# A change to a kernel

A Trainium2 kernel in raw Bass. Each change is traced through the code before it is run; then its result is given, and at the end why.

## The inputs

From the reference program:

~~~python
kernel_name = 'mk_perceiver_d2_seqx_r8_18cf1c'
~~~

The reference program's inputs, by name, type and shape:

~~~text
x: float32 [1, 64, 256]
ctx_512: float32 [1, 6272, 64]
L0_xattn_Wq: float32 [256, 256]
L0_xattn_Wkv_expand: float32 [512, 64]
L0_xattn_Wout: float32 [256, 256]
L0_attn_gamma: float32 [256]
L0_attn_beta: float32 [256]
L0_attn_W_in: float32 [1024, 256]
L0_attn_W_out: float32 [256, 512]
L0_attn_dt: float32 [512]
L0_ffn_Wg: float32 [8, 256, 256]
L0_ffn_Wu: float32 [8, 256, 256]
L0_ffn_Wd: float32 [8, 256, 256]
L0_ffn_Ga: float32 [2, 256, 64]
L0_ffn_Gb: float32 [2, 64, 256]
L0_ffn_Ua: float32 [2, 256, 64]
L0_ffn_Ub: float32 [2, 64, 256]
L0_ffn_Da: float32 [2, 256, 64]
L0_ffn_Db: float32 [2, 64, 256]
L0_ffn_Wr: float32 [256, 8]
L0_ffn_temperature: float32 [1]
L1_xattn_Wq: float32 [2048, 256]
L1_xattn_w_kc_q: float32 [16, 128, 192]
L1_xattn_w_kc_kv: float32 [16, 128, 64]
L1_xattn_W_qr: float32 [16, 192, 64]
L1_xattn_W_kr: float32 [16, 64, 64]
L1_xattn_Wo: float32 [256, 2048]
L1_attn_W_attn: float32 [256, 768]
L1_attn_b_attn: float32 [768]
L1_attn_W_proj: float32 [256, 256]
L1_attn_b_proj: float32 [256]
L1_ffn_router_w: float32 [32, 256]
L1_ffn_w_gate: float32 [32, 256, 96]
L1_ffn_w_up: float32 [32, 256, 96]
L1_ffn_w_down: float32 [32, 96, 256]
~~~

## The kernel

This version passes the check below. Parts that the changes do not touch are left out, as marked.

~~~python
from contextlib import ExitStack
import math
import numpy as np
import concourse.bass as bass
from concourse import mybir
F32 = mybir.dt.float32
F32R = mybir.dt.float32r
ALU = mybir.AluOpType
ACT = mybir.ActivationFunctionType
AX = mybir.AxisListType.X
P = 128
S = 64
D = 256
DC = D // P
EPS = 1e-5
# ... lines 16 to 18 left out
C_E, C_F, C_R, C_LORA = 8, 256, 64, 2
# ... lines 20 to 22 left out
CTX, L = 6272, 64
NT = CTX // P
X_H, X_K, X_CQ, X_R = 16, 128, 192, 64
X_HALF = X_CQ // 2
E_HD, E_NH = 8, 32
F_E, F_K, F_I = 32, 8, 96
GRP = 2
GH = X_H // GRP
GQ = GH * S
# ... lines 32 to 37 stand in the diff
F_STEPS = F_E // 4
BANK = 512
C_ID, C_CAUS, C_ADDA, C_ADDE, C_PAR, C_BLKA, C_BLKE, C_ROPE, C_ONE, C_NH = (
    0, 128, 192, 256, 320, 322, 330, 346, 602, 666)
C_N = 672
# ... lines 43 to 63 left out
def rope(length, dim, each=2):
    inv = (1.0 / np.float32(10000.0) ** (np.arange(0, dim, 2, dtype=np.float32) / np.float32(dim)))
    f = np.arange(length, dtype=np.float32)[:, None] * inv.astype(np.float32)[None, :]
    return (np.repeat(np.sin(f), each, axis=-1).astype(np.float32),
# ... lines 68 to 76 stand in the diff
        width = (nc.sbuf_usable_end - base) // 4 - 16
        ctx.enter_context(nc.sbuf_tensor("arena", [P, width], F32))
        def at(name, col, shape, dtype=F32):
            assert col + math.prod(shape[1:]) <= width, name
            return nc.alloc_sbuf_tensor_at(name, shape, dtype, offset=base + 4 * col)
# ... lines 82 to 86 left out
        R6 = 32896
        R7 = 36096
        R8 = 42368
        R9 = 45952
        R10 = 49024
        VEC = R10 + C_N + 3 * D + 2 * P
        WORK = VEC + 512
        l0_gu = at("l0_gu", R1, [P, DC, C_E, 2 * C_F])
        l0_down = at("l0_down", R1 + 8192, [P, DC, C_E, D])
        qhk = at("qhk", R1, [P, X_H, S])
# ... lines 97 to 101 left out
        x_wq = at("x_wq", R2, [P, DC, X_H * X_K])
        x_kcq = at("x_kcq", R2 + 4096, [P, X_H, X_CQ])
        x_kckv = at("x_kckv", R2 + 7168, [P, X_H, L])
        l1_down = at("l1_down", R2, [F_I, F_E, D])
        x_wo = at("x_wo", R3, [P, X_H, D])
        att_a = dict(kbd=at("kbd_a", R4, [P, DC, 8, S]), sc=at("sc_a", R4 + 1024, [P, 8, S]),
                     pt=at("pt_a", R4 + 1536, [P, 4, P]))
        x_qk = at("x_qk", R4, [X_HALF, 2, X_H, L])
# ... lines 110 to 117 left out
        keys = at("keys", R5, [P, CTX], F32R)
        att_e = dict(kbd=at("kbd_e", R5, [P, DC, 16, S]), sc=at("sc_e", R5 + 2048, [P, 16, S]),
# ... lines 120 to 134 stand in the diff
        c_mid = at("c_mid", R8, [P, 4, C_F])
        c_midT = at("c_midT", R8 + 1024, [P, 4, 2, P])
        b_win = at("b_win", R9, [P, DC, 2 * B_INNER])
        b_wout = at("b_wout", R9 + 2048, [P, B_INNER // P, D])
# ... lines 139 to 149 stand in the diff
        nrm2 = at("nrm2", R10 + C_N + 2 * D, [S, D])
        xT = at("xT", R10 + C_N + 3 * D, [P, DC, 2, S])
        vec = at("vec", VEC, [P, 512])
# ... lines 153 to 158 stand in the diff
        ident = cst[:, C_ID:C_ID + P]
        rope_q = cst[0:X_HALF, C_ROPE:C_ROPE + 4 * S].rearrange("p (n s) -> p n s", n=4)
        used = [0]
        def cols(w, rows=P):
# ... lines 163 to 165 left out
        stats, mean_var, var_eps, rstd = cols(6, S), cols(2, S), cols(1, S), cols(1, S)
# ... lines 167 to 171 left out
        c_wr = columns[:, 4 * DC + 4:].rearrange("p (c e) -> p c e", c=DC)
        dt_e, dt_w = cols(4), cols(4)
        dt_min, dt_sum, dt_inv = cols(1), cols(1), cols(1)
        temp, temp_inv = cols(1), cols(1)
        inh, zone, dist, w_zone, fallback = cols(8), cols(8), cols(8), cols(8), cols(14)
# ... lines 177 to 180 left out
        ps = ctx.enter_context(nc.psum_tensor("ps", [P, 8 * BANK], F32))
        def bank(b, n=BANK, start=0, rows=slice(0, P)):
            return ps[rows, b * BANK + start:b * BANK + start + n]
        sems = {}
        def ev(name):
            if name not in sems:
                sems[name] = ctx.enter_context(nc.semaphore(name))
            return sems[name]
        def loaded(eng, name):
            eng.wait_ge(ev("ld_" + name), 16 * LOADS[name])
# ... lines 191 to 195 left out
        att = {
            "a": dict(att_a, hd=A_HD, nh=8, blk=C_BLKA, add=C_ADDA, scale=A_HD ** -0.5, wo=a_wo),
            "e": dict(att_e, hd=E_HD, nh=16, blk=C_BLKE, add=C_ADDE,
                      scale=float(np.float32(1.0) / np.sqrt(np.float32(E_HD))), wo=e_wp),
# ... lines 200 to 202 left out
        def _(sp):
            def load(name, dst, src):
                sp.dma_start(dst, src).then_inc(ev("ld_" + name), 16)
# ... lines 206 to 212 left out
            load("b", columns, dram["columns"])
            load("b", temp, dram["temp"].partition_broadcast(P))
# ... lines 215 to 236 stand in the diff
            load("fdown", l1_down[:, :, :], dram["f_down"])
            sp.wait_ge(ev("result"), 1)
            sp.dma_start(out, res[:, :]).then_inc(ev("stored"), 16)
            sp.wait_ge(ev("stored"), 16)
# ... lines 241 to 248 stand in the diff
            norm_scale("b2")
# ... lines 250 to 260 stand in the diff
                    turned[:, :, a:a + half].rearrange("p t (f e) -> p t f e", e=2),
                    ctx_sb[:, :, b:b + half].rearrange("p t (f e) -> p t f e", e=2),
                    sin[:, :, a // 2:a // 2 + half // 2].unsqueeze(3).broadcast_to([P, NT, half // 2, 2]),
                    ALU.mult).then_inc(ev("rope_sin"), 1)
            pool.wait_ge(ev("rope_cos"), 1)
            pool.wait_ge(ev("rope_sin"), 2)
            pool.tensor_tensor(kv[:, :, 0:half], kv[:, :, 0:half], turned[:, :, 0:half],
                               ALU.subtract).then_inc(ev("roped"), 1)
# ... lines 269 to 274 stand in the diff
        def _(act):
            def softmax_exp(t):
                sc = att[t]["sc"]
                act.wait_ge(ev(t + "_shifted"), 1)
                act.activation(sc[:, :, :], sc[:, :, :], ACT.Exp).then_inc(ev(t + "_exp"), 1)
            def probs_turned(t):
                pairs = att[t]["nh"] // 2
# ... lines 282 to 285 left out
            act.activation(dt_e, dt_col, ACT.Exp, bias=dt_min, scale=-1.0).then_inc(ev("dt_exp"), 1)
            act.activation(dt_row[:, :], dt_row[:, :], ACT.Exp, bias=dt_min, scale=-1.0,
                           accum_out=dt_sum).then_inc(ev("dt_exp"), 1)
            softmax_exp("a")
            act.preload_act_table(ACT.Sigmoid)
# ... lines 291 to 348 stand in the diff
                act.wait_ge(ev("weighted"), (g + 1) * NT)
                act.activation(ctx_un[:, g, :], bank(4 * g, GQ, rows=slice(0, L + 1)),
                               ACT.Copy).then_inc(ev("ctx_un"), 1)
# ... lines 352 to 363 left out
        @block.vector
        def _(dve):
# ... lines 366 to 378 stand in the diff
                nh, hd, kbd = a["nh"], a["hd"], a["kbd"]
                blk = cst[:, a["blk"]:a["blk"] + nh].unsqueeze(2).broadcast_to([P, nh, S])
# ... lines 381 to 417 left out
                link(dve, dve.tensor_tensor(sc[:, :, :], sc[:, :, :], mask(a["add"]), ALU.add))
# ... lines 419 to 431 left out
            def add_halves(done, count, b, last):
                dve.wait_ge(ev(done), count)
                link(dve, dve.tensor_tensor(res[:, :], bank(b, D, rows=slice(0, S)), res[:, :], ALU.add))
                ins = dve.tensor_tensor(res[:, :], bank(b, D, rows=slice(S, 2 * S)), res[:, :], ALU.add)
                if last:
                    ins.then_inc(ev("result"), 1)
                else:
                    link(dve, ins)
# ... lines 440 to 446 left out
            dve.tensor_reduce(dt_min, dt_row[:, :], AX, ALU.min).then_inc(ev("dt_min"), 1)
            dve.reciprocal(temp_inv, temp).then_inc(ev("temp_inv"), 1)
            softmax("a")
            dve.wait_ge(ev("dt_exp"), 2)
            link(dve, dve.reciprocal(dt_inv, dt_sum))
            link(dve, dve.tensor_scalar(dt_w, dt_e, dt_inv, None, ALU.mult))
# ... lines 453 to 459 stand in the diff
            for c in range(DC):
                dve.tensor_scalar(xT[:, c, 0, :], bank(0, S, c * S), gamma[:, c:c + 1], beta[:, c:c + 1],
                                  ALU.mult, ALU.add).then_inc(ev("b_xT"), 1)
# ... lines 463 to 471 left out
            dve.tensor_tensor(b_z[:, :, :], b_z[:, :, :], b_sig[:, 4:8, :], ALU.mult).then_inc(ev("b_gated"), 1)
            dve.wait_ge(ev("b_out"), 1)
            ins = dve.tensor_tensor(res[:, :], bank(0, D, rows=slice(0, S)), res[:, :], ALU.add)
            ins.then_inc(ev("b_done"), 1)
# ... lines 476 to 493 stand in the diff
            dve.scalar_tensor_tensor(dist, dist, -1.0, dist, ALU.mult, ALU.max).then_inc(ev("c_dist"), 1)
# ... lines 495 to 513 left out
            link(dve, dve.reciprocal(w_sum, w_sum))
# ... lines 515 to 538 stand in the diff
                dve.tensor_tensor(q_hi_sin[:, hs, :], hi, tab(2), ALU.mult).then_inc(ev("q_rot"), 1)
                dve.tensor_tensor(q_lo_sin[:, hs, :], lo, tab(3), ALU.mult).then_inc(ev("q_rot"), 1)
                dve.wait_ge(ev("q_rot"), 4 * (n + 1))
                dve.tensor_tensor(q_lo[:, hs, :], q_lo[:, hs, :], q_hi_sin[:, hs, :],
                                  ALU.subtract).then_inc(ev("q_roped"), 1)
                dve.tensor_tensor(q_hi[:, hs, :], q_hi[:, hs, :], q_lo_sin[:, hs, :],
                                  ALU.add).then_inc(ev("q_roped"), 1)
# ... lines 546 to 595 stand in the diff
                turn(NPASS - 1)
# ... lines 597 to 634 left out
            for u in range(F_STEPS):
                b = u % 2
                dve.wait_ge(ev("f_silu"), u + 1)
                for j in range(2):
                    dve.scalar_tensor_tensor(f_mid[:, b, j, :], f_mid[:, b, j, :], w_f[:, 2 * u + j:2 * u + j + 1],
                                             bank(2 + b, F_I, (2 * j + 1) * F_I), ALU.mult,
                                             ALU.mult).then_inc(ev("f_mid"), 1)
# ... lines 642 to 645 left out
                    "p (j q) -> p j q", j=2)).then_inc(ev("f_midT"), 1)
# ... lines 647 to 656 stand in the diff
                nh, hd, pt = a["nh"], a["hd"], a["pt"]
                pairs = nh // 2
# ... lines 659 to 693 left out
            ins.then_inc(ev("a_k_psum"), 1)
# ... lines 695 to 701 stand in the diff
                for d in range(DC):
                    ins = pe.matmul(bank(3, S, c * S), a_wq[:, d, c * P:(c + 1) * P], xT[:, d, 0, :],
# ... lines 704 to 710 stand in the diff
                for d in range(DC):
# ... lines 712 to 715 left out
            for e in range(B_INNER // P):
# ... lines 717 to 726 stand in the diff
                                        start=True, stop=True)
                    ins.then_inc(ev("lora_psum"), 1)
            for e in range(C_LORA):
                r = slice(e * C_R, (e + 1) * C_R)
# ... lines 731 to 804 stand in the diff
                if h % 8 == 7:
                    ins.then_inc(ev("qbig_psum"), 1)
            for h in range(X_H):
# ... lines 808 to 869 stand in the diff
            one = cst[L:L + 1, C_ONE:C_ONE + 1]
# ... lines 871 to 879 left out
            for g in range(GRP):
                pe.wait_ge(ev("ctx_n"), g + 1)
                for h in range(GH):
                    r = slice((h % 2) * S, (h % 2) * S + S)
# ... lines 884 to 890 stand in the diff
                for c in range(DC):
# ... lines 892 to 895 left out
            for d in range(DC):
                ins = pe.matmul(bank(2, D), xT[:, d, :, :].rearrange("p e s -> p (e s)"), e_w[:, d, 2 * D:3 * D],
# ... lines 898 to 904 stand in the diff
                ins = pe.matmul(bank(1, F_E), xT[:, d, :, :].rearrange("p e s -> p (e s)"), f_wr[:, d, :],
# ... lines 906 to 953 left out
    lora = np.stack([a["L0_ffn_Ga"].swapaxes(1, 2), a["L0_ffn_Gb"], a["L0_ffn_Ua"].swapaxes(1, 2),
                     a["L0_ffn_Ub"], a["L0_ffn_Da"].swapaxes(1, 2), a["L0_ffn_Db"]], 1)
# ... lines 956 to 989 left out
    dram = {k: nc.dram_tensor(k, v.shape, F32, kind="ExternalInput").ap() for k, v in data.items()}
# ... lines 991 to 994 left out
~~~

## The check

Each version is built for the chip and then run in the instruction-level simulator with its race detector on. The run must end, and the outputs must be finite and agree with the reference within bounds. A version can fail by a data race, a semaphore race, a deadlock, NaN or inf, wrong values, a read of memory that it has not written, or a refusal by the build. The simulator fills memory that was never written with NaN and refuses most reads of bytes that still belong to an earlier tile.

## Change 1, to the kernel above

~~~diff
--- before.py
+++ after.py
@@ -32,6 +32,8 @@
 QT = GQ // P
 BODY = 7
 NPASS = NT // BODY
+KEYS_FIRST = 8
+KGROUPS = -(-NT // 4)
 CHUNK = BODY * P
 HALF = CHUNK // 2
 HALVES = ((0, 4), (4, BODY))
@@ -68,9 +70,13 @@
             np.repeat(np.cos(f), each, axis=-1).astype(np.float32))
 SLOT = (0, 1, 2, 0, 1, 2, 1)
 SLOT_AGE = (4, 2, 4, 3, 3, 3, 2)
-MAX_AFTER = (1, 2, 4, 5)
+SPLIT = (0, 1, 2, 3, 0, 1, 2)
+SPLIT_AGE = (3, 3, 3, 7, 4, 4, 4)
+LAG = 2
+MAX_AFTER = (1, 1, 1, 1, 1, 1, 2)
+NORMS = ("a", "b", "b2", "c", "d", "e", "f")
 LOADS = dict(x=1, cst=1, actx=2, awkv=1, awq=1, awo=1, b=3, bw=2, lora=1, cgu=1, cdown=1, ctx=1,
-             rope=1, wr=2, wo=2, wq=2, fwr=1, ebias=2, ew=2, fgu=1, fdown=1)
+             rope=1, wr=2, wo=2, wq=1, kcq=1, fwr=1, ebias=2, ew=2, fgu=1, fdown=1)
 def build(nc, dram, out):
     with ExitStack() as ctx:
         base = -(-nc.sbuf_base // 64) * 64
@@ -120,15 +126,16 @@
                      pt=at("pt_e", R5 + 3072, [P, 8, P]))
         f_mid = at("f_mid", R5 + 4096, [P, 2, 2, F_I])
         f_midT = at("f_midT", R5 + 4480, [F_I, 2, 2, P])
-        kv = at("kv", R6, [P, NT, L + 1])
+        kv = at("kv", R6, [P, NT, L])
         ctx_sb = at("ctx_sb", R7, [P, NT, L])
         rope_sb = at("rope_sb", R7 + 3136, [P, 2, NT, L // 2])
         probs = at("probs", R7, [P, 3, GQ])
         st_hl = at("st_hl", R7 + 1536, [P, CHUNK], F32R)
         st_h1 = at("st_h1", R7 + 2432, [P, CHUNK], F32R)
-        st_kv = at("st_kv", R7 + 3328, [P, BODY, L + 1])
-        q_hh = at("q_hh", R7 + 3784, [P, X_H * S], F32R)
-        q_lm = at("q_lm", R7 + 4808, [P, X_H * S], F32R)
+        q_hh = at("q_hh", R7 + 3328, [P, X_H * S], F32R)
+        q_lm = at("q_lm", R7 + 4352, [P, X_H * S], F32R)
+        probs_h = at("probs_h", R7 + 5376, [P, 4, GQ], F32R)
+        probs_l = at("probs_l", R7 + 7424, [P, 4, GQ], F32R)
         x_wqr = at("x_wqr", R8, [P, X_H // 2, X_CQ])
         x_wkr = at("x_wkr", R8 + 1536, [P, X_H // 2, L])
         lora = at("lora", R8 + 2048, [P, 6, D])
@@ -139,11 +146,11 @@
         ctx_un = at("ctx_un", R9, [L + 1, GRP, GQ])
         ctx_n = at("ctx_n", R9 + 1024, [L, GRP, GQ])
         den_diag = at("den_diag", R9 + 2048, [P, QT, P])
-        key_max = at("key_max", R9 + 2560, [P, QT, NPASS])
-        q_max = at("q_max", R9 + 2592, [P, QT])
-        den_inv = at("den_inv", R9 + 2600, [P, GRP * QT])
-        f_wr = at("f_wr", R9 + 2608, [P, DC, F_E])
-        e_bv = at("e_bv", R9 + 2672, [P, D])
+        key_max = at("key_max", R9 + 2560, [P, QT, 2 * NPASS])
+        q_max = at("q_max", R9 + 2616, [P, QT])
+        den_inv = at("den_inv", R9 + 2624, [P, GRP * QT])
+        f_wr = at("f_wr", R9 + 2632, [P, DC, F_E])
+        e_bv = at("e_bv", R9 + 2696, [P, D])
         cst = at("cst", R10, [P, C_N])
         res = at("res", R10 + C_N, [S, D])
         nrm = at("nrm", R10 + C_N + D, [S, D])
@@ -153,6 +160,8 @@
         b_clip = at("b_clip", WORK, [P, 8, S])
         b_sig = at("b_sig", WORK + 512, [P, 8, S])
         b_z = at("b_z", WORK + 1024, [P, 4, S])
+        st_kvh = at("st_kvh", WORK, [P, BODY, L + 1], F32R)
+        st_kvl = at("st_kvl", WORK + 512, [P, BODY, L + 1], F32R)
         vbd = at("vbd", WORK + 1280, [P, D])
         oT = at("oT", WORK + 1536, [P, P])
         e_bp = at("e_bp", WORK + 1664, [S, D])
@@ -215,22 +224,23 @@
             load("awo", a_wo[:, :, :], dram["a_wo"])
             load("bw", b_win[:, :, :], dram["b_win"])
             load("bw", b_wout[:, :, :], dram["b_wout"])
-            load("lora", lora[:, :, :], dram["lora"])
-            load("cgu", l0_gu[:, :, :, :], dram["c_gu"])
-            load("cdown", l0_down[:, :, :, :], dram["c_down"])
             load("ctx", ctx_sb[:, :, :], dram["ctx"])
             load("rope", rope_sb[:, :, :, :], dram["rope"])
             load("wr", x_wqr[:, :, :], dram["x_wqr"])
             load("wr", x_wkr[:, :, :], dram["x_wkr"])
+            load("lora", lora[:, :, :], dram["lora"])
+            load("cgu", l0_gu[:, :, :, :], dram["c_gu"])
+            load("cdown", l0_down[:, :, :, :], dram["c_down"])
+            load("wq", x_wq[:, :, :], dram["x_wq"])
+            load("kcq", x_kcq[:, :, :], dram["x_kcq"])
             load("wo", x_kckv[:, :, :], dram["x_kckv"])
             load("wo", x_wo[:, :, :], dram["x_wo"])
-            load("wq", x_wq[:, :, :], dram["x_wq"])
-            load("wq", x_kcq[:, :, :], dram["x_kcq"])
             sp.wait_ge(ev("b_done"), 1)
             load("fwr", f_wr[:, :, :], dram["f_wr"])
             load("ebias", e_bv[:, :], dram["e_b"][2 * D:3 * D].partition_broadcast(P))
             load("ebias", e_bp[:, :], dram["e_bp"].partition_broadcast(S))
             sp.wait_ge(ev("q_low"), GRP)
+            sp.wait_ge(ev("wo_fold_psum"), X_H // 2)
             load("ew", e_w[:, :, :], dram["e_w"])
             load("ew", e_wp[:, :, :], dram["e_wp"])
             load("fgu", l1_gu[:, :, :, :], dram["f_gu"])
@@ -241,8 +251,8 @@
         @block.gpsimd
         def _(pool):
             def norm_scale(t):
-                pool.wait_ge(ev(t + "_var"), 1)
-                pool.tensor_tensor(rstd, var_eps, cst[0:S, C_NH:C_NH + 1], ALU.pow).then_inc(ev(t + "_rstd"), 1)
+                pool.wait_ge(ev("variance"), 1 + NORMS.index(t))
+                pool.tensor_tensor(rstd, var_eps, cst[0:S, C_NH:C_NH + 1], ALU.pow).then_inc(ev("rstd"), 1)
             loaded(pool, "cst")
             norm_scale("a")
             norm_scale("b")
@@ -250,11 +260,10 @@
             norm_scale("c")
             loaded(pool, "ctx")
             loaded(pool, "rope")
-            pool.memset(kv[:, :, L:L + 1], 1.0).then_inc(ev("kv_ones"), 1)
             half = L // 2
             pairs = ctx_sb[:, :, :].rearrange("p t (f e) -> p t f e", e=2)
             sin, cos = rope_sb[:, 0, :, :], rope_sb[:, 1, :, :]
-            pool.tensor_tensor(kv[:, :, 0:L].rearrange("p t (f e) -> p t f e", e=2), pairs,
+            pool.tensor_tensor(kv[:, :, :].rearrange("p t (f e) -> p t f e", e=2), pairs,
                                cos.unsqueeze(3).broadcast_to([P, NT, half, 2]), ALU.mult).then_inc(ev("rope_cos"), 1)
             for a, b in ((0, half), (half, 0)):
                 pool.tensor_tensor(
@@ -269,6 +278,27 @@
             pool.tensor_tensor(kv[:, :, half:L], kv[:, :, half:L], turned[:, :, half:L],
                                ALU.add).then_inc(ev("roped"), 1)
             norm_scale("d")
+            def stage_kv(g, i, half):
+                a, b = HALVES[half]
+                n = i * 2 + (g * 2 * NPASS + half)
+                src = kv[:, bass.ds(i * BODY + a, b - a), :] if not isinstance(i, int) else \
+                    kv[:, i * BODY + a:i * BODY + b, :]
+                free = i * BODY + (g * NT - (BODY - b))
+                if not isinstance(free, int) or free > 0:
+                    pool.wait_ge(ev("weighted"), free)
+                pool.tensor_copy(st_kvh[:, a:b, 0:L], src).then_inc(ev("kv_high"), 1)
+                pool.wait_ge(ev("kv_high"), n + 1)
+                pool.tensor_tensor(st_kvl[:, a:b, 0:L], src, st_kvh[:, a:b, 0:L].bitcast(F32),
+                                   ALU.subtract).then_inc(ev("kv_staged"), 1)
+            pool.wait_ge(ev("b_done"), 1)
+            pool.memset(st_kvh[:, :, L:L + 1].bitcast(F32), 1.0).then_inc(ev("kv_ones"), 1)
+            pool.memset(st_kvl[:, :, L:L + 1].bitcast(F32), 0.0).then_inc(ev("kv_ones"), 1)
+            for g in range(GRP):
+                for half in range(2):
+                    stage_kv(g, 0, half)
+                with pool.Fori(1, NPASS) as i:
+                    for half in range(2):
+                        stage_kv(g, i, half)
             norm_scale("e")
             norm_scale("f")
         @block.scalar
@@ -291,58 +321,64 @@
             probs_turned("a")
             act.wait_ge(ev("b_clipped"), 1)
             act.activation(b_sig[:, :, :], b_clip[:, :, :], ACT.Sigmoid).then_inc(ev("b_sigmoid"), 1)
-            act.wait_ge(ev("c_logits"), 1)
-            act.wait_ge(ev("temp_inv"), 1)
-            act.activation(inh, bank(1, C_E), ACT.Sigmoid, scale=temp_inv).then_inc(ev("c_inh"), 1)
-            act.preload_act_table(ACT.Exp)
             for n in range(4):
                 act.wait_ge(ev("qk_fold_psum"), n + 1)
                 act.activation(x_qk[:, n // 2, 8 * (n % 2):8 * (n % 2) + 8, :],
                                bank(2 + n, rows=slice(0, X_HALF)).rearrange("p (h d) -> p h d", h=8),
                                ACT.Copy).then_inc(ev("qk_fold"), 1)
+            act.wait_ge(ev("c_logits"), 1)
+            act.wait_ge(ev("temp_inv"), 1)
+            act.activation(inh, bank(1, C_E), ACT.Sigmoid, scale=temp_inv).then_inc(ev("c_inh"), 1)
+            act.preload_act_table(ACT.Exp)
             act.wait_ge(ev("c_dist"), 1)
             act.activation(w_zone, dist, ACT.Exp, scale=-1.0 / 0.1).then_inc(ev("c_exp"), 1)
             act.activation(fallback[:, 0:C_E], dist, ACT.Exp, scale=-1.0 / 0.3).then_inc(ev("c_exp"), 1)
             act.preload_act_table(ACT.Silu)
-            act.wait_ge(ev("qk_fold_psum"), 4)
             act.wait_ge(ev("lora_psum"), 8)
             for j in range(C_E // 2):
                 act.wait_ge(ev("c_gu"), j + 1)
                 act.activation(c_mid[:, j, :], bank(2 + j, C_F), ACT.Silu).then_inc(ev("c_silu"), 1)
             act.preload_act_table(ACT.Exp)
+            def keys_high(n):
+                w = min(4, NT - 4 * n) * P
+                act.wait_ge(ev("keysT"), n + 1)
+                act.activation(keys[0:L, n * BANK:n * BANK + w], bank(n % 2, w, rows=slice(0, L)),
+                               ACT.Copy).then_inc(ev("keys_high"), 1)
+            for n in range(2):
+                keys_high(n)
             for n in range(2):
                 act.wait_ge(ev("c_midT_psum"), n + 1)
                 act.activation(c_midT[:, 2 * n:2 * n + 2, :, :],
-                               bank(6 + n).rearrange("p (j f q) -> p j f q", j=2, f=2),
+                               bank(2 + n).rearrange("p (j f q) -> p j f q", j=2, f=2),
                                ACT.Copy).then_inc(ev("c_midT"), 1)
+            for n in range(2, KGROUPS):
+                keys_high(n)
+            for n in range(2):
+                act.wait_ge(ev("qhk_psum"), n + 1)
+                act.activation(qhk[:, 8 * n:8 * n + 8, :], bank(6 + n).rearrange("p (h s) -> p h s", h=8),
+                               ACT.Copy).then_inc(ev("qhk"), 1)
+            for g in range(GRP):
+                q, at_q = bank(2 + g, GQ, rows=slice(0, L)), slice(g * GQ, (g + 1) * GQ)
+                act.wait_ge(ev("q_psum"), g + 1)
+                act.activation(q_hh[0:L, at_q], q, ACT.Copy).then_inc(ev("q_high"), 1)
+                act.activation(q_hh[L:2 * L, at_q], q, ACT.Copy).then_inc(ev("q_high"), 1)
             for n in range(X_H // 2):
                 act.wait_ge(ev("wo_fold_psum"), n + 1)
                 act.activation(x_wo[0:L, 2 * n:2 * n + 2, :],
-                               bank(4 + n % 2, rows=slice(0, L)).rearrange("p (h d) -> p h d", h=2),
+                               bank(n % 2, rows=slice(0, L)).rearrange("p (h d) -> p h d", h=2),
                                ACT.Copy).then_inc(ev("wo_fold"), 1)
-            for n in range(-(-NT // 4)):
-                w = min(4, NT - 4 * n) * P
-                act.wait_ge(ev("keysT"), n + 1)
-                act.activation(keys[0:L, n * BANK:n * BANK + w], bank(6 + n % 2, w, rows=slice(0, L)),
-                               ACT.Copy).then_inc(ev("keys_high"), 1)
-            for n in range(2):
-                act.wait_ge(ev("qhk_psum"), n + 1)
-                act.activation(qhk[:, 8 * n:8 * n + 8, :], bank(1 + n).rearrange("p (h s) -> p h s", h=8),
-                               ACT.Copy).then_inc(ev("qhk"), 1)
-            for g in range(GRP):
-                q, at_q = bank(1 + g, GQ, rows=slice(0, L)), slice(g * GQ, (g + 1) * GQ)
-                act.wait_ge(ev("q_psum"), g + 1)
-                act.activation(q_hh[0:L, at_q], q, ACT.Copy).then_inc(ev("q_high"), 1)
-                act.activation(q_hh[L:2 * L, at_q], q, ACT.Copy).then_inc(ev("q_high"), 1)
             for g in range(GRP):
                 def exps(i):
                     for j in range(BODY):
                         t = i * BODY + (g * NT + j)
+                        scores = bank(1 + SLOT[j], GQ)
                         act.wait_ge(ev("scores"), t + 1)
+                        if not (isinstance(t, int) and t < SPLIT_AGE[j]):
+                            act.wait_ge(ev("weighted"), t + (1 - SPLIT_AGE[j]))
+                        act.activation(probs_h[:, SPLIT[j], :], scores, ACT.Exp).then_inc(ev("probs_high"), 1)
                         if not (isinstance(t, int) and t < SLOT_AGE[j]):
-                            act.wait_ge(ev("weighted"), t + (1 - SLOT_AGE[j]))
-                        act.activation(probs[:, SLOT[j], :], bank(1 + SLOT[j], GQ),
-                                       ACT.Exp).then_inc(ev("probs"), 1)
+                            act.wait_ge(ev("probs_low"), t + (1 - SLOT_AGE[j]))
+                        act.activation(probs[:, SLOT[j], :], scores, ACT.Exp).then_inc(ev("probs"), 1)
                 exps(0)
                 with act.Fori(1, NPASS) as i:
                     exps(i)
@@ -366,13 +402,13 @@
             def norm(t, src, dst):
                 link(dve, dve.bn_stats(stats, src))
                 link(dve, dve.bn_aggr(mean_var, stats))
-                dve.tensor_scalar(var_eps, mean_var[:, 1:2], EPS, None, ALU.add).then_inc(ev(t + "_var"), 1)
-                dve.wait_ge(ev(t + "_rstd"), 1)
+                dve.tensor_scalar(var_eps, mean_var[:, 1:2], EPS, None, ALU.add).then_inc(ev("variance"), 1)
+                dve.wait_ge(ev("rstd"), 1 + NORMS.index(t))
                 dve.tensor_scalar(dst, src, mean_var[:, 0:1], rstd, ALU.subtract,
-                                  ALU.mult).then_inc(ev(t + "_norm"), 1)
-            def turned_twice(t):
+                                  ALU.mult).then_inc(ev("norm"), 1)
+            def turned_twice(t, b=0):
                 dve.wait_ge(ev(t + "_xT_psum"), 1)
-                src = bank(0, 2 * S).rearrange("p (c s) -> p c s", c=DC).unsqueeze(2)
+                src = bank(b, 2 * S).rearrange("p (c s) -> p c s", c=DC).unsqueeze(2)
                 dve.tensor_copy(xT[:, :, :, :], src.broadcast_to([P, DC, 2, S])).then_inc(ev(t + "_xT"), 1)
             def head_blocks(t):
                 a = att[t]
@@ -453,7 +489,7 @@
             dve.wait_ge(ev("a_out"), 1)
             link(dve, dve.tensor_tensor(res[:, :], bank(2, D, rows=slice(0, S)), res[:, :], ALU.add))
             norm("b", res[:, :], nrm[:, :])
-            dve.wait_ge(ev("b_norm"), 1)
+            dve.wait_ge(ev("norm"), 1 + NORMS.index("b"))
             norm("b2", nrm[:, :], nrm2[:, :])
             link(dve, dve.tensor_tensor(res[:, :], res[:, :], nrm[:, :], ALU.add))
             dve.wait_ge(ev("b_xT_psum"), 1)
@@ -476,18 +512,6 @@
             dve.wait_ge(ev("b_done"), 1)
             norm("c", res[:, :], nrm[:, :])
             turned_twice("c")
-            loaded(dve, "cgu")
-            loaded(dve, "cdown")
-            for e in range(C_LORA):
-                for d in range(DC):
-                    dve.wait_ge(ev("lora_psum"), 1 + e * DC + d)
-                    dve.tensor_tensor(l0_gu[:, d, e, :], bank(2 + e * DC + d), l0_gu[:, d, e, :],
-                                      ALU.add).then_inc(ev("lora_in"), 1)
-            for e in range(C_LORA):
-                for d in range(DC):
-                    dve.wait_ge(ev("lora_psum"), 5 + e * DC + d)
-                    dve.tensor_tensor(l0_down[:, d, e, :], bank(6 + e, D, d * D), l0_down[:, d, e, :],
-                                      ALU.add).then_inc(ev("lora_in"), 1)
             dve.wait_ge(ev("c_inh"), 1)
             dve.tensor_scalar(zone, inh, GOLDEN_LOWER, None, ALU.is_ge).then_inc(ev("c_zone"), 1)
             link(dve, dve.tensor_scalar(dist, inh, GOLDEN_CENTER, None, ALU.subtract))
@@ -515,24 +539,40 @@
             for half in range(2):
                 r = slice(half * S, half * S + S)
                 link(dve, dve.tensor_scalar(w_c[r, :], w_zone.rearrange("p (j e) -> p e j", e=2)[r, half, :], w_sum[r, :], None, ALU.mult))
+            loaded(dve, "cgu")
+            for e in range(C_LORA):
+                for d in range(DC):
+                    dve.wait_ge(ev("lora_psum"), 1 + e * DC + d)
+                    dve.tensor_tensor(l0_gu[:, d, e, :], bank(2 + e * DC + d), l0_gu[:, d, e, :],
+                                      ALU.add).then_inc(ev("lora_in"), 1)
             for j in range(C_E // 2):
                 dve.wait_ge(ev("c_silu"), j + 1)
                 dve.scalar_tensor_tensor(c_mid[:, j, :], c_mid[:, j, :], w_c[:, j:j + 1], bank(2 + j, C_F, C_F),
                                          ALU.mult, ALU.mult).then_inc(ev("c_mid"), 1)
-            add_halves("c_sum", 1, 0, False)
-            norm("d", res[:, :], nrm[:, :])
-            for n in range(-(-NT // 4)):
+            def keys_low(n):
                 w = min(4, NT - 4 * n) * P
                 dve.wait_ge(ev("keys_high"), n + 1)
-                dve.tensor_tensor(keys[L:2 * L, n * BANK:n * BANK + w], bank(6 + n % 2, w, rows=slice(0, L)),
+                dve.tensor_tensor(keys[L:2 * L, n * BANK:n * BANK + w], bank(n % 2, w, rows=slice(0, L)),
                                   keys[0:L, n * BANK:n * BANK + w].bitcast(F32),
                                   ALU.subtract).then_inc(ev("keys_low"), 1)
-            turned_twice("d")
+            for n in range(KEYS_FIRST):
+                keys_low(n)
+            loaded(dve, "cdown")
+            for e in range(C_LORA):
+                for d in range(DC):
+                    dve.wait_ge(ev("lora_psum"), 5 + e * DC + d)
+                    dve.tensor_tensor(l0_down[:, d, e, :], bank(6 + e, D, d * D), l0_down[:, d, e, :],
+                                      ALU.add).then_inc(ev("lora_in"), 1)
+            add_halves("c_sum", 1, 4, False)
+            norm("d", res[:, :], nrm[:, :])
+            for n in range(KEYS_FIRST, KGROUPS):
+                keys_low(n)
+            turned_twice("d", 5)
             for n in range(2):
                 hs = slice(8 * n, 8 * n + 8)
                 def tab(k):
                     return rope_q[:, k, :].unsqueeze(1).broadcast_to([X_HALF, 8, S])
-                lo, hi = (bank(b + n, rows=slice(0, X_HALF)).rearrange("p (h s) -> p h s", h=8) for b in (3, 5))
+                lo, hi = (bank(b + n, rows=slice(0, X_HALF)).rearrange("p (h s) -> p h s", h=8) for b in (2, 4))
                 dve.wait_ge(ev("qbig_psum"), n + 1)
                 dve.tensor_tensor(q_lo[:, hs, :], lo, tab(0), ALU.mult).then_inc(ev("q_rot"), 1)
                 dve.tensor_tensor(q_hi[:, hs, :], hi, tab(1), ALU.mult).then_inc(ev("q_rot"), 1)
@@ -546,50 +586,56 @@
             for g in range(GRP):
                 at_q = slice(g * GQ, (g + 1) * GQ)
                 dve.wait_ge(ev("q_high"), 2 * (g + 1))
-                dve.tensor_tensor(q_lm[0:L, at_q], bank(1 + g, GQ, rows=slice(0, L)),
+                dve.tensor_tensor(q_lm[0:L, at_q], bank(2 + g, GQ, rows=slice(0, L)),
                                   q_hh[0:L, at_q].bitcast(F32), ALU.subtract).then_inc(ev("q_low"), 1)
             dve.memset(st_h1[L:L + 1, :].bitcast(F32), 1.0).then_inc(ev("st_ones"), 1)
             def stage(g, i, half):
                 a, b = HALVES[half]
                 src = bass.ds(i * CHUNK + a * P, (b - a) * P) if not isinstance(i, int) else \
                     slice(i * CHUNK + a * P, i * CHUNK + b * P)
-                kv_src = bass.ds(i * BODY + a, b - a) if not isinstance(i, int) else \
-                    slice(i * BODY + a, i * BODY + b)
                 free = i * BODY + (g * NT - (BODY - b))
                 if not isinstance(free, int) or free > 0:
-                    dve.wait_ge(ev("weighted"), free)
+                    dve.wait_ge(ev("scores"), free)
                 dve.tensor_copy(st_hl[:, a * P:b * P], keys[:, src].bitcast(F32)).then_inc(ev("staged"), 1)
                 dve.tensor_copy(st_h1[0:L, a * P:b * P], keys[0:L, src].bitcast(F32)).then_inc(ev("staged"), 1)
-                dve.tensor_copy(st_kv[:, a:b, :], kv[:, kv_src, :]).then_inc(ev("staged"), 1)
-            def maximum(g, i, j):
-                n = i * QT + (g * QT * NPASS + j)
-                two = ps[:, (4 + 2 * (j % 2)) * BANK:(6 + 2 * (j % 2)) * BANK].rearrange("p (b k) -> p b k", b=2)
-                dst = key_max[:, j, bass.ds(i, 1)] if not isinstance(i, int) else key_max[:, j, i:i + 1]
+            def maximum(g, i, m):
+                n = i * 2 * QT + (g * 2 * QT * NPASS + m)
+                j, k = m // 2, m % 2
+                dst = key_max[:, j, bass.ds(i * 2 + k, 1)] if not isinstance(i, int) else \
+                    key_max[:, j, 2 * i + k:2 * i + k + 1]
                 dve.wait_ge(ev("max_scores"), n + 1)
-                dve.tensor_reduce(dst, two[:, :, 0:HALF], mybir.AxisListType.XY, ALU.max).then_inc(ev("key_max"), 1)
+                dve.tensor_reduce(dst, bank(4 + m % 4, HALF), AX, ALU.max).then_inc(ev("key_max"), 1)
+            def low(g, i, j):
+                t = i * BODY + (g * NT + j)
+                dve.wait_ge(ev("probs"), t + 1)
+                dve.tensor_tensor(probs_l[:, SPLIT[j], :], probs[:, SLOT[j], :],
+                                  probs_h[:, SPLIT[j], :].bitcast(F32), ALU.subtract).then_inc(ev("probs_low"), 1)
             def shift(g):
-                dve.wait_ge(ev("key_max"), (g + 1) * QT * NPASS)
+                dve.wait_ge(ev("key_max"), (g + 1) * 2 * QT * NPASS)
                 dve.tensor_reduce(q_max[:, :], key_max[:, :, :], AX, ALU.max).then_inc(ev("q_max"), 1)
                 dve.wait_ge(ev("q_max_row"), g + 1)
                 dve.tensor_scalar(q_lm[L:L + 1, g * GQ:(g + 1) * GQ], bank(5, GQ, rows=slice(L, L + 1)), -1.0,
                                   None, ALU.mult).then_inc(ev("q_shift"), 1)
-            dve.wait_ge(ev("kv_ones"), 1)
-            dve.wait_ge(ev("roped"), 2)
-            for j in range(QT):
-                maximum(0, 0, j)
+            for m in range(2 * QT):
+                maximum(0, 0, m)
             with dve.Fori(1, NPASS) as i:
-                for j in range(QT):
-                    maximum(0, i, j)
+                for m in range(2 * QT):
+                    maximum(0, i, m)
             stage(0, 0, 0)
             shift(0)
             for g in range(GRP):
                 def turn(i):
-                    stage(g, i, 1)
-                    for j in range(QT):
-                        if j == QT - 1 and not (isinstance(i, int) and i == NPASS - 1):
+                    m = 0
+                    for j in range(BODY):
+                        if j == 1:
+                            stage(g, i, 1)
+                        if j == 5 and not (isinstance(i, int) and i == NPASS - 1):
                             stage(g, i + 1, 0)
+                        low(g, i, j)
                         if g + 1 < GRP:
-                            maximum(g + 1, i, j)
+                            for _ in range(MAX_AFTER[j]):
+                                maximum(g + 1, i, m)
+                                m += 1
                 turn(0)
                 with dve.Fori(1, NPASS - 1) as i:
                     turn(i)
@@ -647,10 +693,10 @@
             add_halves("f_down", F_STEPS, 0, True)
         @block.tensor
         def _(pe):
-            def turn_x(t, src, event):
-                pe.wait_ge(ev(event), 1)
+            def turn_x(t, src, norm, b=0):
+                pe.wait_ge(ev("norm"), 1 + NORMS.index(norm))
                 for c in range(DC):
-                    ins = pe.transpose(bank(0, S, c * S), src[:, c * P:(c + 1) * P], ident[0:S, 0:S])
+                    ins = pe.transpose(bank(b, S, c * S), src[:, c * P:(c + 1) * P], ident[0:S, 0:S])
                 ins.then_inc(ev(t + "_xT_psum"), 1)
             def small_attention(t):
                 a = att[t]
@@ -695,7 +741,7 @@
             pe.matmul(bank(2, D), a_ctx[:, :, :].rearrange("p e s -> p (e s)"), a_wkv[:, D:2 * D],
                       start=True, stop=True).then_inc(ev("a_v_psum"), 1)
             loaded(pe, "cst")
-            turn_x("a", nrm, "a_norm")
+            turn_x("a", nrm, "a")
             loaded(pe, "awq")
             pe.wait_ge(ev("a_xT"), 1)
             for c in range(DC):
@@ -704,7 +750,7 @@
                                     start=(d == 0), stop=(d == DC - 1))
             ins.then_inc(ev("a_q_psum"), 1)
             small_attention("a")
-            turn_x("b", nrm2, "b2_norm")
+            turn_x("b", nrm2, "b2")
             loaded(pe, "bw")
             pe.wait_ge(ev("b_xT"), DC)
             for e in range(2 * B_INNER // P):
@@ -717,10 +763,26 @@
                 ins = pe.matmul(bank(0, D, rows=slice(0, S)), b_z[:, e, :], b_wout[:, e, :],
                                 start=(e == 0), stop=(e == B_INNER // P - 1))
             ins.then_inc(ev("b_out"), 1)
+            loaded(pe, "wr")
+            for n in range(4):
+                half, hh = n // 2, n % 2
+                r = slice(hh * S, hh * S + S)
+                for h in range(8):
+                    ins = pe.matmul(bank(2 + n, L, h * L, rows=slice(0, X_HALF)),
+                                    x_wqr[r, h, half * X_HALF:(half + 1) * X_HALF], x_wkr[r, h, :],
+                                    start=True, stop=True)
+                ins.then_inc(ev("qk_fold_psum"), 1)
+            turn_x("c", nrm, "c")
+            pe.wait_ge(ev("c_xT"), 1)
+            for d in range(DC):
+                ins = pe.matmul(bank(1, C_E), xT[:, d, :, :].rearrange("p e s -> p (e s)"), c_wr[:, d, :],
+                                start=(d == 0), stop=(d == DC - 1))
+            ins.then_inc(ev("c_logits"), 1)
             loaded(pe, "lora")
             for e in range(C_LORA):
                 r = slice(e * C_R, (e + 1) * C_R)
                 for d in range(DC):
+                    pe.wait_ge(ev("qk_fold"), e * DC + d + 1)
                     for k in range(2):
                         ins = pe.matmul(bank(2 + e * DC + d, C_F, k * C_F),
                                         lora[r, 2 * k, d * P:(d + 1) * P], lora[r, 2 * k + 1, :],
@@ -731,74 +793,57 @@
                 for d in range(DC):
                     pe.matmul(bank(6 + e, D, d * D), lora[r, 4, d * P:(d + 1) * P], lora[r, 5, :],
                               start=True, stop=True).then_inc(ev("lora_psum"), 1)
-            turn_x("c", nrm, "c_norm")
-            pe.wait_ge(ev("c_xT"), 1)
-            for d in range(DC):
-                ins = pe.matmul(bank(1, C_E), xT[:, d, :, :].rearrange("p e s -> p (e s)"), c_wr[:, d, :],
-                                start=(d == 0), stop=(d == DC - 1))
-            ins.then_inc(ev("c_logits"), 1)
-            loaded(pe, "wr")
-            for n in range(4):
-                half, hh = n // 2, n % 2
-                r = slice(hh * S, hh * S + S)
-                pe.wait_ge(ev("lora_in"), n + 1)
-                for h in range(8):
-                    ins = pe.matmul(bank(2 + n, L, h * L, rows=slice(0, X_HALF)),
-                                    x_wqr[r, h, half * X_HALF:(half + 1) * X_HALF], x_wkr[r, h, :],
-                                    start=True, stop=True)
-                ins.then_inc(ev("qk_fold_psum"), 1)
-            pe.wait_ge(ev("lora_in"), 8)
+            pe.wait_ge(ev("lora_in"), 4)
             for j in range(C_E // 2):
-                pe.wait_ge(ev("qk_fold"), j + 1)
                 for d in range(DC):
                     for e in range(2):
                         ins = pe.matmul(bank(2 + j, rows=slice(e * S, e * S + S)), xT[:, d, 0, :],
                                         l0_gu[:, d, 2 * j + e, :], start=(d == 0), stop=(d == DC - 1))
                 ins.then_inc(ev("c_gu"), 1)
+            def turn_keys(n):
+                if n >= 2:
+                    pe.wait_ge(ev("keys_low"), n - 1)
+                for t in range(4 * n, min(4 * n + 4, NT)):
+                    ins = pe.transpose(bank(n % 2, P, (t % 4) * P, rows=slice(0, L)), kv[:, t, :], ident)
+                ins.then_inc(ev("keysT"), 1)
+            pe.wait_ge(ev("roped"), 2)
+            pe.wait_ge(ev("c_inh"), 1)
             for n in range(2):
+                turn_keys(n)
+            for n in range(2):
+                pe.wait_ge(ev("c_mid"), 2 * n + 2)
                 for j in range(2 * n, 2 * n + 2):
-                    pe.wait_ge(ev("c_mid"), j + 1)
                     for f in range(2):
-                        ins = pe.transpose(bank(6 + n, P, (j % 2) * 2 * P + f * P), c_mid[:, j, f * P:(f + 1) * P],
+                        ins = pe.transpose(bank(2 + n, P, (j % 2) * 2 * P + f * P), c_mid[:, j, f * P:(f + 1) * P],
                                            ident)
                 ins.then_inc(ev("c_midT_psum"), 1)
+            for n in range(2, KEYS_FIRST):
+                turn_keys(n)
+            pe.wait_ge(ev("lora_in"), 8)
             for j in range(C_E // 2):
                 pe.wait_ge(ev("c_midT"), j // 2 + 1)
                 for f in range(2):
                     for e in range(2):
-                        ins = pe.matmul(bank(0, D, rows=slice(e * S, e * S + S)), c_midT[:, j, f, e * S:e * S + S],
+                        ins = pe.matmul(bank(4, D, rows=slice(e * S, e * S + S)), c_midT[:, j, f, e * S:e * S + S],
                                         l0_down[:, f, 2 * j + e, :], start=(j + f == 0),
                                         stop=(j == C_E // 2 - 1 and f == 1))
             ins.then_inc(ev("c_sum"), 1)
-            loaded(pe, "wo")
-            for n in range(X_H // 2):
-                if n >= 2:
-                    pe.wait_ge(ev("wo_fold"), n - 1)
-                for h in range(2 * n, 2 * n + 2):
-                    ins = pe.matmul(bank(4 + n % 2, D, (h % 2) * D, rows=slice(0, L)), x_kckv[:, h, :],
-                                    x_wo[:, h, :], start=True, stop=True)
-                ins.then_inc(ev("wo_fold_psum"), 1)
-            pe.wait_ge(ev("roped"), 2)
-            for n in range(-(-NT // 4)):
-                if n >= 2:
-                    pe.wait_ge(ev("keys_low"), n - 1)
-                for t in range(4 * n, min(4 * n + 4, NT)):
-                    ins = pe.transpose(bank(6 + n % 2, P, (t % 4) * P, rows=slice(0, L)), kv[:, t, 0:L], ident)
-                ins.then_inc(ev("keysT"), 1)
-            turn_x("d", nrm, "d_norm")
+            for n in range(KEYS_FIRST, KGROUPS):
+                turn_keys(n)
+            turn_x("d", nrm, "d", 5)
             loaded(pe, "wq")
             pe.wait_ge(ev("d_xT"), 1)
             for h in range(X_H):
                 for d in range(DC):
-                    ins = pe.matmul(bank(1 + h // 8, S, (h % 8) * S), x_wq[:, d, h * X_K:(h + 1) * X_K],
+                    ins = pe.matmul(bank(6 + h // 8, S, (h % 8) * S), x_wq[:, d, h * X_K:(h + 1) * X_K],
                                     xT[:, d, 0, :], start=(d == 0), stop=(d == DC - 1))
                 if h % 8 == 7:
                     ins.then_inc(ev("qhk_psum"), 1)
-            pe.wait_ge(ev("keys_low"), -(-NT // 4))
+            loaded(pe, "kcq")
             for h in range(X_H):
                 if h % 8 == 0:
                     pe.wait_ge(ev("qhk"), h // 8 + 1)
-                for half, b in ((0, 3), (1, 5)):
+                for half, b in ((0, 2), (1, 4)):
                     ins = pe.matmul(bank(b + h // 8, S, (h % 8) * S, rows=slice(0, X_HALF)),
                                     x_kcq[:, h, half * X_HALF:(half + 1) * X_HALF], qhk[:, h, :],
                                     start=True, stop=True)
@@ -808,62 +853,83 @@
                 if h % 8 == 0:
                     pe.wait_ge(ev("q_roped"), 2 * (h // 8 + 1))
                 for half, q in ((0, q_lo), (1, q_hi)):
-                    ins = pe.matmul(bank(1 + h // 8, S, (h % 8) * S, rows=slice(0, L)), x_qk[:, half, h, :],
+                    ins = pe.matmul(bank(2 + h // 8, S, (h % 8) * S, rows=slice(0, L)), x_qk[:, half, h, :],
                                     q[:, h, :], start=(half == 0), stop=(half == 1))
                 if h % 8 == 7:
                     ins.then_inc(ev("q_psum"), 1)
-            def max_scores(g, i, j):
-                n = i * QT + (g * QT * NPASS + j)
-                if not isinstance(n, int) or n >= 2:
-                    pe.wait_ge(ev("key_max"), n - 1)
-                q = q_hh[:, g * GQ + j * P:g * GQ + (j + 1) * P]
-                for k in range(2):
-                    src = bass.ds(i * CHUNK + k * HALF, HALF) if not isinstance(i, int) else \
-                        slice(i * CHUNK + k * HALF, i * CHUNK + (k + 1) * HALF)
-                    ins = pe.matmul(bank(4 + 2 * (j % 2) + k, HALF), q, keys[:, src], start=True, stop=True)
-                ins.then_inc(ev("max_scores"), 1)
+            def max_scores(g, i, m):
+                n = i * 2 * QT + (g * 2 * QT * NPASS + m)
+                j, k = m // 2, m % 2
+                if not isinstance(n, int) or n >= 4:
+                    pe.wait_ge(ev("key_max"), n - 3)
+                src = bass.ds(i * CHUNK + k * HALF, HALF) if not isinstance(i, int) else \
+                    slice(i * CHUNK + k * HALF, i * CHUNK + (k + 1) * HALF)
+                pe.matmul(bank(4 + m % 4, HALF), q_hh[:, g * GQ + j * P:g * GQ + (j + 1) * P], keys[:, src],
+                          start=True, stop=True).then_inc(ev("max_scores"), 1)
             def max_row(g):
                 pe.wait_ge(ev("q_max"), g + 1)
                 for j in range(QT):
                     ins = pe.matmul(bank(5, P, j * P, rows=slice(L, L + 1)), q_max[:, j:j + 1], ident,
                                     start=True, stop=True)
                 ins.then_inc(ev("q_max_row"), 1)
-            pe.wait_ge(ev("q_high"), 2 * GRP)
-            for j in range(QT):
-                max_scores(0, 0, j)
+            pe.wait_ge(ev("keys_low"), KGROUPS)
+            pe.wait_ge(ev("q_high"), 2)
+            for m in range(4):
+                max_scores(0, 0, m)
+            loaded(pe, "wo")
+            for n in range(X_H // 2):
+                if n >= 2:
+                    pe.wait_ge(ev("wo_fold"), n - 1)
+                for h in range(2 * n, 2 * n + 2):
+                    ins = pe.matmul(bank(n % 2, D, (h % 2) * D, rows=slice(0, L)), x_kckv[:, h, :],
+                                    x_wo[:, h, :], start=True, stop=True)
+                ins.then_inc(ev("wo_fold_psum"), 1)
+                if n < 4:
+                    max_scores(0, 0, 4 + n)
             with pe.Fori(1, NPASS) as i:
-                for j in range(QT):
-                    max_scores(0, i, j)
+                for m in range(2 * QT):
+                    max_scores(0, i, m)
             max_row(0)
+            pe.wait_ge(ev("q_low"), GRP)
             for g in range(GRP):
                 at_q = slice(g * GQ, (g + 1) * GQ)
                 def weight(t, j, first, last):
-                    pe.wait_ge(ev("probs"), t + 1)
-                    pe.matmul(bank(4 * g, GQ, rows=slice(0, L + 1)), st_kv[:, j, :], probs[:, SLOT[j], :],
-                              start=first, stop=last).then_inc(ev("weighted"), 1)
+                    acc, p_h, p_l = bank(4 * g, GQ, rows=slice(0, L + 1)), probs_h[:, SPLIT[j], :], probs_l[:, SPLIT[j], :]
+                    pe.wait_ge(ev("probs_high"), t + 1)
+                    pe.matmul(acc, st_kvh[:, j, :], p_h, start=first, stop=False)
+                    pe.matmul(acc, st_kvl[:, j, :], p_h, start=False, stop=False)
+                    pe.wait_ge(ev("probs_low"), t + 1)
+                    pe.matmul(acc, st_kvh[:, j, :], p_l, start=False, stop=last).then_inc(ev("weighted"), 1)
                 def passes(i):
                     first = isinstance(i, int) and i == 0
+                    m = 0
                     for j in range(BODY):
                         t = i * BODY + (g * NT + j)
                         if j in (0, 4):
-                            pe.wait_ge(ev("staged"), i * 6 + (g * 6 * NPASS + (3 if j == 0 else 6)))
+                            pe.wait_ge(ev("staged"), i * 4 + (g * 4 * NPASS + (2 if j == 0 else 4)))
                         if not (isinstance(t, int) and t < SLOT_AGE[j]):
                             pe.wait_ge(ev("probs"), t + (1 - SLOT_AGE[j]))
                         sc = bank(1 + SLOT[j], GQ)
                         pe.matmul(sc, st_hl[:, j * P:(j + 1) * P], q_hh[:, at_q], start=True, stop=False)
                         pe.matmul(sc, st_h1[0:L + 1, j * P:(j + 1) * P], q_lm[0:L + 1, at_q], start=False,
                                   stop=True).then_inc(ev("scores"), 1)
-                        if not (first and j == 0):
-                            weight(t - 1, (j - 1) % BODY, first and j == 1, False)
-                        if g + 1 < GRP and j in MAX_AFTER:
-                            max_scores(g + 1, i, MAX_AFTER.index(j))
+                        if not (first and j < LAG):
+                            if (j - LAG) % BODY in (0, 4):
+                                pe.wait_ge(ev("kv_staged"), i * 2 + (g * 2 * NPASS + (1 if j == LAG else 2)))
+                            weight(t - LAG, (j - LAG) % BODY, first and j == LAG, False)
+                        if g + 1 < GRP:
+                            for _ in range(MAX_AFTER[j]):
+                                max_scores(g + 1, i, m)
+                                m += 1
                 pe.wait_ge(ev("q_shift"), g + 1)
                 if g == 0:
                     pe.wait_ge(ev("st_ones"), 1)
+                    pe.wait_ge(ev("kv_ones"), 2)
                 passes(0)
                 with pe.Fori(1, NPASS) as i:
                     passes(i)
-                weight((g + 1) * NT - 1, BODY - 1, False, True)
+                for j in range(BODY - LAG, BODY):
+                    weight(g * NT + NT - BODY + j, j, False, j == BODY - 1)
                 if g + 1 < GRP:
                     max_row(g + 1)
             pe.wait_ge(ev("ctx_un"), GRP)
@@ -884,7 +950,7 @@
                     ins = pe.matmul(bank(7, D, rows=r), ctx_n[:, g, h * S:(h + 1) * S], x_wo[0:L, g * GH + h, :],
                                     start=(g == 0 and h < 2), stop=(g == GRP - 1 and h >= GH - 2))
             ins.then_inc(ev("d_sum"), 1)
-            turn_x("e", nrm, "e_norm")
+            turn_x("e", nrm, "e")
             loaded(pe, "ew")
             pe.wait_ge(ev("e_xT"), 1)
             for name, b, col in (("q", 3, 0), ("k", 1, D)):
@@ -898,7 +964,7 @@
                                 start=(d == 0), stop=(d == DC - 1))
             ins.then_inc(ev("e_v_psum"), 1)
             small_attention("e")
-            turn_x("f", nrm, "f_norm")
+            turn_x("f", nrm, "f")
             loaded(pe, "fwr")
             pe.wait_ge(ev("f_xT"), 1)
             for d in range(DC):
~~~

### Trace

1. Diff in order.
 - Constants: KEYS_FIRST=8, KGROUPS=13, SPLIT/SPLIT_AGE, LAG=2, new MAX_AFTER, NORMS; `LOADS` splits kcq from wq.
 - Memory: kv loses its ones column; q_hh and q_lm move; probs_h and probs_l go at R7+5376 and R7+7424; key_max doubles and its neighbours shift; st_kvh and st_kvl go at WORK and WORK+512.
 - SP: loads reordered; wait on `wo_fold_psum` added before ew.
 - Pool: shared variance/rstd; stage_kv with kv_high, kv_staged, kv_ones.
 - ACT: qk_fold earlier, keys_high interleaved, wo_fold moved after q_high and into banks 0/1, two exps per tile.
 - DVE: shared norm semaphores, lora adds later, keys_low split, banks moved, `low` added, eight maxima per pass.
 - PE: qk fold before lora, keys in banks 0/1, c_midT in 2/3, c_sum in 4, d transpose in 5, qhk in 6/7, q in 2/3, wo fold in 0/1 among the max scores, three weight matmuls per tile.

2. Norm semaphores. DVE increments `variance`, then waits `rstd` at 1+index; Pool increments it in the same a, b, b2, c, d, e, f order. The b transpose waits `norm` >= 3, c waits 4, d waits 5. Each count has one producer and one meaning. Closed by `dve.wait_ge(ev("rstd"), 1 + NORMS.index(t))`.

3. Space. R8 = R7+6272. probs_h covers R7+5376..7424 and probs_l 7424..9472, which is R8+3200, below R9 = R8+3584. They cover the end of rope_sb, x_wqr, x_wkr, c_mid, c_midT and part of lora. Those were last read by Pool before `roped` and by the c-layer matmuls, all before q_psum on PE. key_max holds 4*14=56 columns, 2560..2616, meeting q_max exactly. st_kvh needs 455 of 512 columns and st_kvl ends at WORK+967, before b_z at +1024. Pool waits `b_done` before the memsets, after the b_clip and b_sig readers.

4. qk fold and lora. The qk fold writes banks 2..5 after the b_out matmuls, whose b_z operand is made after DVE evacuated a's PSUM there. Lora writes bank 2+n after `qk_fold` >= n+1. c_gu waits `lora_in` >= 4. Down-lora sits in banks 6/7 until `lora_in` 8; qhk uses them only after that wait. Clean.

5. Keys in banks 0/1. `pe.wait_ge(ev("c_inh"), 1)` covers bank 1's logits read and, through c_xT, bank 0. At n=2 PE waits `keys_low` >= 1, so bank 0 was read by ACT and DVE; at n=12 it waits 11, tile 10, same bank. The last group has w=128. Could the interleaving block? PE does keys 0,1, midT 0,1, keys 2..7; ACT does keys_high 0,1, c_midT 0,1, then 2..12; DVE does c_mid, keys_low 0..7, down lora, c_sum, norm d, 8..12. Each wait has a producer that is reachable. c_midT into banks 2/3 waits `c_mid` 2 then 4. c_sum in bank 4 follows c_mid 4. No cycle.

6. d layer. The transpose in bank 5 follows c_mid 4. qbig uses banks 2,3 (c_midT evacuated), 4 (c_sum read before norm d) and 5 (d_xT waited). q_psum in bank 2+h//8 waits `q_roped` 2 and 4, after the DVE reads. Max scores m=0..3 write banks 4..7: 4/5 are free by q_roped 4, 6/7 by `qhk` 2. `q_high` >= 2 covers all 512 columns of group 0. For n>=4 the wait `key_max` >= n-3 covers index n-4, same bank.

7. wo fold. PE writes `bank(n % 2, ...)` for n=0..7, waiting `wo_fold` >= n-1 from n=2. Banks 0/1 were freed by `keys_low` 13. The last trip, n=7, waits `wo_fold` >= 6 and writes bank 1; ACT's activation n=7 then reads bank 1, rows 0..63, producing count 8. SP waits only on `wo_fold_psum`, which is PE's own count. Which later PE write touches bank 1, and does it wait for count 8?

8. The first scores tile uses `sc = bank(1 + SLOT[j], GQ)`; SLOT[0]=0 gives bank 1, all 128 rows. The waits PE passes between n=7 and that write are: key_max for max scores (DVE), `q_max` >= 1 (DVE), `q_low` >= 2 (DVE), `q_shift` >= 1 (DVE), `st_ones` (DVE), `kv_ones` >= 2 (Pool) and `staged` >= 2 (DVE). The `probs` wait is skipped because t=0 < SLOT_AGE[0]=4. Could one of these carry ACT's progress past wo_fold 8? DVE after q_low waits only `max_scores`, `key_max` and `q_max_row`, with no ACT semaphore; its last ACT wait is `q_high` 4, which ACT reaches before wo_fold. Pool waits only `b_done`, its own counts and `weighted`. So ACT's read of bank 1 for n=7 and PE's write of scores tile 0 are unordered. `wo_fold` has no wait above 6 on PE. The interval is filled with 48 max-score matmuls, so on a usual schedule ACT finishes first, but that is timing, not order. The Trainium skill's PSUM page says two engines on one bank and quadrant must be guarded by semaphores.

9. The other first trips: tile 1 in bank 2 and tile 2 in bank 3 are covered by `pe.wait_ge(ev("q_low"), GRP)`. Bank 0's first weight at j=2 waits `probs_high` >= 1, which ACT increments after wo_fold 8. Only bank 1 is uncovered.

10. Main loop. SPLIT ages: j=0 reuses j=4 of the previous pass (3), j=3 itself (7), j=4 reuses j=0 (4); all match. SLOT ages match too, and probs is freed by `probs_low`. `staged` advances 4 per pass: waits 2,4 at i=0, 26,28 at i=6. `kv_staged` waits 2i+1 at j=2 and 2i+2 at j=6. stage_kv at i=1 half 0 waits `weighted` 4, and stage at i=1 waits `scores` 4, as tiles 0..3 need. MAX_AFTER sums to 8. weight(t-2) needs low(t-2), which DVE reaches before later maxima. The tail weights tiles 47 and 48. No deadlock here.

11. Operands. Pool touches SBUF only. The ones and zeros columns are written through F32 bitcasts, as for st_h1, and PE waits both. High/low products omit only low times low, so values stay accurate.

12. Ranking: the only fault found is the unordered ACT read and PE write of PSUM bank 1 at the first scores tile, missing from the wait graph on every schedule. The race detector is expected to report it; numbers would otherwise be right. The forecast is a data race.

Verdict before the run: it fails with a data race (chance of passing: 10 in 100).

### Result

The version failed with a data race.

~~~text
PsumBankConflict: PSUM bank conflict (core 0): PE WRITE(ps) and the earlier Activation READ(ps) both use PSUM bank 1, partitions 0-31, and nothing orders them: the earlier instruction is Activation instruction #45 and engine PE is only synchronized with Activation instructions through #43.
Prior Instruction I-374 : ACT Activation wait:S[wo_fold_psum]>=8 out=[dt.float32@x_wo_61_set+3584:[[4096, 64], [1, 512]]] in=[dt.float32@ps_set+512:[[4096, 64], [1, 512]], 0, 1, 0] func=ActivationFunctionType.Copy  update:S[wo_fold]++1
Current Instruction I-1825 :  PE Matmult wait:S[staged]>=2 out=[dt.float32@ps_set+512:[[4096, 128], [1, 512]]] in=[dt.float32r@q_hh_86_set:[[1024, 128], [1, 512]], dt.float32r@st_hl_84_set:[[896, 128], [1, 128]]] start_tensor_calc=True stop_tensor_calc=False tile_size=(128, 128) tile_position=(0, 0) 
~~~

## Trying a fix

Steps 7 and 8 found this: Activation #45 is the n=7 `wo_fold` copy, and PE's bank 1 write waiting `staged` >= 2 is scores tile 0. #43 matches `wo_fold` >= 6. The repair is a wait for all eight copies before the scores.

~~~diff
--- before.py
+++ after.py
@@ -892,4 +892,5 @@
             max_row(0)
             pe.wait_ge(ev("q_low"), GRP)
+            pe.wait_ge(ev("wo_fold"), X_H // 2)
             for g in range(GRP):
                 at_q = slice(g * GQ, (g + 1) * GQ)
~~~

The new wait orders both last copies, n=6 in bank 0 and n=7 in bank 1, before tile 0. `wo_fold` reaches exactly 8, and those copies need only `wo_fold_psum`, which PE has already supplied, so no cycle arises. No space or other count changes. The pipeline's ages and bank waits recount correctly; the remaining risk is a fault later in the loops or in left-out lines that this early stop concealed. Chance of passing: 85 in 100.

The patched version passed the check.

The pass confirms that waiting for all eight `wo_fold` copies orders the bank 1 pair, and the check found no second fault behind it; the patched version was not run on a chip. The wait cures the fault: it is a real dependency on ACT. It gives up no overlap that was safe, because tile 0 is PE's first scores write and uses bank 1, which the last copy reads. The change's rearranged loops all stay.

## Why change 1 failed

The deciding rule, in the message and in the Trainium skill's PSUM page, is that two engines on one bank and quadrant need ordering. Before the change, ACT drained the fold from banks 4/5 ahead of the `keys_high` copies, so PE's wait `pe.wait_ge(ev("keys_low"), -(-NT // 4))`, passed before it next wrote those banks, already implied it.

On a chip an actual overlap raises `PSUM_COLLISION` and corrupts data. The 48 intervening max-score matmuls make overlap unlikely, but nothing forbids it (not run).

The trace in hindsight. Steps 7 and 8 decided it, and step 9 rightly left bank 1 as the uncovered one. The figure of 48 holds: 6 trips of 8.

One false detail in step 8: "Pool waits only `b_done`, its own counts and `weighted`". Before the `kv_ones` memsets Pool also waits for its loads and, in `norm_scale("d")`, for `variance` >= 5. These come from SP's loads and DVE, and `variance` 5 follows keys_low 0..7, not the wo fold, so the conclusion stands.

Step 4's claim about a's PSUM banks rests partly on left-out lines. The patched version adds only the `wo_fold` wait, and its pass is consistent with the other closures.

To carry over. When a PSUM evacuation moves in its engine's order or into other banks, check for each bank that its last evacuation is ordered before the next write there by another engine, either by its own count or by a later count that implies it. The ring wait of n - 1 inside the loop does not cover the last copies.
